# A change to a kernel

A Trainium2 kernel in raw Bass. Each change is traced through the code before it is run; then its result is given, and at the end why.

## The inputs

From the reference program:

~~~python
kernel_name = 'mk_hybrid_d1_jaxref_r8_1a0f43'
~~~

The reference program's inputs, by name, type and shape:

~~~text
L0_attn_a_x: float32 [2, 1024, 256]
L0_attn_a_Wq: float32 [256, 256]
L0_attn_a_Wk: float32 [256, 256]
L0_attn_a_Wv: float32 [256, 256]
L0_attn_a_Wo: float32 [256, 256]
L0_attn_b_attn_norm_w: float32 [256]
L0_attn_b_Wq: float32 [256, 256]
L0_attn_b_Wk: float32 [256, 256]
L0_attn_b_Wv: float32 [256, 256]
L0_attn_b_conv_q: float32 [256, 4]
L0_attn_b_conv_k: float32 [256, 4]
L0_attn_b_conv_v: float32 [256, 4]
L0_attn_b_Wbeta: float32 [32, 256]
L0_attn_b_out_norm_w: float32 [256]
L0_attn_b_Wout: float32 [256, 256]
L0_attn_b_mlp_norm_w: float32 [256]
L0_attn_b_Wgate: float32 [704, 256]
L0_attn_b_Wup: float32 [704, 256]
L0_attn_b_Wdown: float32 [256, 704]
L0_ffn_w_up_q: int32 [1024, 256]
L0_ffn_w_up_scale: float32 [1024, 4]
L0_ffn_b_up: float32 [1024]
L0_ffn_w_up_lora_a: float32 [256, 16]
L0_ffn_w_up_lora_b: float32 [16, 1024]
L0_ffn_w_down_q: int32 [256, 1024]
L0_ffn_w_down_scale: float32 [256, 16]
L0_ffn_b_down: float32 [256]
L0_ffn_w_down_lora_a: float32 [1024, 16]
L0_ffn_w_down_lora_b: float32 [16, 256]
~~~

## The kernel

This version passes the check below. Parts that the changes do not touch are left out, as marked.

~~~python
import concourse.bass as bass
from concourse import mybir
from contextlib import ExitStack
F32 = mybir.dt.float32
BF16 = mybir.dt.bfloat16
I32 = mybir.dt.int32
ACT = mybir.ActivationFunctionType
ALU = mybir.AluOpType
AX = mybir.AxisListType
B, T, D = 2, 1024, 256
H, DK = 32, 8
W = 128
NB = T // W
BT = B * W
KT = D // 128
HH = D // 128
HPH = H // HH
FF = 1024
FT = FF // 128
RANK = 16
QBLK = 64
INTER = 704
IT = (INTER + 127) // 128
TAPS = 4
C = 4
NC_ = W // C
VH = 2
VR = DK // VH
PAIRS_K = [(i, j) for i in range(1, C) for j in range(i)]
PAIRS_Q = [(i, j) for i in range(C) for j in range(i + 1)]
NPK, NPQ = len(PAIRS_K), len(PAIRS_Q)
PIECE_PAIRS = [(0, 0), (0, 1), (1, 0), (1, 1), (0, 2), (2, 0)]
SROWS = DK * len(PIECE_PAIRS)
MROW = SROWS
PADROW = SROWS + 3
BIG = 1e30
LOG_EXP_SET = "natural_log_exp_and_others"
LN_EPS, RMS_EPS, L2_MIN2 = 1e-5, 1e-6, 1e-24
HALF = FT // 2
# ... lines 40 to 47 stand in the diff
    with ExitStack() as ctx:
        def sb(name, shape, dt=F32):
            return ctx.enter_context(nc.sbuf_tensor(name, shape, dt))
        def sem(name):
            return ctx.enter_context(nc.semaphore(name))
        q_pieces = nc.dram_tensor("q_pieces", (NB, 3, HH, 128, B, W), BF16, kind="Internal").ap()
        k_pieces = nc.dram_tensor("k_pieces", (3, HH, 128, B, W + T), BF16, kind="Internal").ap()
        lane_q = nc.dram_tensor("lane_q", (B, HH, 128, W), F32, kind="Internal").ap()
        lane_k = nc.dram_tensor("lane_k", (B, HH, 128, W), F32, kind="Internal").ap()
        lane_v = nc.dram_tensor("lane_v", (B, HH, 128, W), F32, kind="Internal").ap()
        lane_o = nc.dram_tensor("lane_o", (B, HH, 128, W), F32, kind="Internal").ap()
        ident = sb("ident", [128, 128])
        ones = sb("ones", [128, 128])
        head_sum = sb("head_sum", [128, 128])
        to_lanes = sb("to_lanes", [128, B * HH, 128])
        edge_mask_f = sb("edge_mask_f", [128, 2 * SUB])
        tri_mask_f = sb("tri_mask_f", [128, 2 * W])
        identb = sb("identb", [128, 128], BF16)
        edge_mask = sb("edge_mask", [128, 2 * SUB], BF16)
        tri_mask = sb("tri_mask", [128, 2 * W], BF16)
        stack_cols = sb("stack_cols", [128, 2])
        eps = sb("eps", [128, 6])
        wqkv_a = sb("wqkv_a", [128, KT, 3 * D])
        wo_a = sb("wo_a", [128, KT, D])
        wqkv_b = sb("wqkv_b", [128, KT, 3 * D])
        wbeta = sb("wbeta", [128, KT, B, 128])
        wout_b = sb("wout_b", [128, KT, D])
        wgu = sb("wgu", [128, KT, 2 * INTER])
        wdown_b = sb("wdown_b", [128, IT, D])
        norm_w = sb("norm_w", [128, 3, KT])
        conv_w = sb("conv_w", [128, 3, HH, TAPS])
# ... lines 79 to 113 left out
        q_stack = sb("q_stack", [128, 2, HPH, W], BF16)
        k_stack = sb("k_stack", [128, 2, HPH, 2 * W], BF16)
        v_ext = sb("v_ext", [128, B, 2, H, VE])
        mx = sb("mx", [128, NG, HPH])
        nmx = sb("nmx", [128, NG, HPH])
        mpieces = sb("mpieces", [128, NG, 5, HPH], BF16)
        m_rows = sb("m_rows", [3 * HPH, 2, W], BF16)
        probs = sb("probs", [128, 3, 2 * 2 * W])
        o_rows = tok_c[:].rearrange("p b d -> p (b d)")
        rden = sb("rden", [128, HPH])
# ... lines 124 to 150 left out
        quant_in = sem("quant_in")
        lora_in = sem("lora_in")
        lora_prod = sem("lora_prod")
        lora_added = sem("lora_added")
        consts_cast = sem("consts_cast")
        weights_scaled = sem("weights_scaled")
        zeroed = sem("zeroed")
        pad_out = sem("pad_out")
        x_loaded = sem("x_loaded")
        x_used = sem("x_used")
        vstep = sem("vstep")
        astep = sem("astep")
        gstep = sem("gstep")
        x_again = sem("x_again")
        vars_next = sem("vars_next")
        rstd_next = sem("rstd_next")
        tok_next_ready = sem("tok_next_ready")
        turned_next = sem("turned_next")
        feat_next = sem("feat_next")
        v_kept = sem("v_kept")
        vars_ready = sem("vars_ready")
        rstd_ready = sem("rstd_ready")
        tok_ready = sem("tok_ready")
        turned = sem("turned")
        feat_ready = sem("feat_ready")
        qkv_done = sem("qkv_done")
        piece1 = sem("piece1")
        rest1 = sem("rest1")
        piece2 = sem("piece2")
        piece3 = sem("piece3")
# ... lines 181 to 186 stand in the diff
        max_done = sem("max_done")
        mpieces_ready = sem("mpieces_ready")
        m_turned = sem("m_turned")
        m_copied = sem("m_copied")
        m_in = [sem("m_in0"), sem("m_in1")]
        scores2 = sem("scores2")
        exp_done = sem("exp_done")
        pv_done = sem("pv_done")
        o_copied = sem("o_copied")
        o_turned = sem("o_turned")
        o_scaled = sem("o_scaled")
        wo_done = sem("wo_done")
        x1_ready = sem("x1_ready")
        x1b_ready = sem("x1b_ready")
        hid_done = sem("hid_done")
        hid_ready = sem("hid_ready")
        ffn_done = sem("ffn_done")
        x2_ready = sem("x2_ready")
        z_ready = sem("z_ready")
        projb_done = sem("projb_done")
        raw_ready = sem("raw_ready")
        beta_ready = sem("beta_ready")
        beta_exp = sem("beta_exp")
        conv_ready = sem("conv_ready")
        silu_ready = sem("silu_ready")
        sq_ready = sem("sq_ready")
        ss_done = sem("ss_done")
        rn_ready = sem("rn_ready")
        unit_ready = sem("unit_ready")
        prod_ready = sem("prod_ready")
# ... lines 217 to 222 left out
        held = sem("held")
        scanned = sem("scanned")
        terms_ready = sem("terms_ready")
        o_ready = sem("o_ready")
        o_out = sem("o_out")
        o_in = sem("o_in")
        osq_ready = sem("osq_ready")
        oss_done = sem("oss_done")
        ors_ready = sem("ors_ready")
        on_ready = sem("on_ready")
        wout_done = sem("wout_done")
        y_ready = sem("y_ready")
        xy_ready = sem("xy_ready")
        var_c_ready = sem("var_c_ready")
        rstd_c_ready = sem("rstd_c_ready")
        tok_c_ready = sem("tok_c_ready")
        turned_c = sem("turned_c")
        feat_c_ready = sem("feat_c_ready")
        gu_done = sem("gu_done")
        gate_ready = sem("gate_ready")
        act_ready = sem("act_ready")
        mlp_half = sem("mlp_half")
        mlp_done = sem("mlp_done")
        x3_ready = sem("x3_ready")
        x3b_ready = sem("x3b_ready")
        hid_c_done = sem("hid_c_done")
        hid_c_ready = sem("hid_c_ready")
        ffn_c_half = sem("ffn_c_half")
        ffn_c_done = sem("ffn_c_done")
        out_ready = sem("out_ready")
# ... lines 253 to 259 stand in the diff
            (wqkv_a[:], a["wqkv_a"].rearrange("(k p) n -> p k n", p=128)),
            (wo_a[:], a["wo_a"].rearrange("(k p) n -> p k n", p=128)),
            (b_up[:], a["b_up"]),
            (b_dn[:], a["b_dn"].broadcast_to([128, D])),
            (conv_w[:], a["conv_w"]),
            (wqkv_b[:], a["wqkv_b"].rearrange("(k p) n -> p k n", p=128)),
            (wbeta[:], a["wbeta"].rearrange("(k p) b n -> p k b n", p=128)),
            (norm_w[:], a["norm_w"]),
            (wout_b[:], a["wout_b"].rearrange("(k p) n -> p k n", p=128)),
            (wgu[:], a["wgu"].rearrange("(k p) n -> p k n", p=128)),
        ]
        consts = [(ident[:], a["ident"]), (ones[:], a["ones"]), (head_sum[:], a["head_sum"]),
                  (to_lanes[:], a["to_lanes"]), (edge_mask_f[:], a["edge_mask"]),
                  (tri_mask_f[:], a["tri_mask"]), (stack_cols[:], a["stack_cols"]), (eps[:], a["eps"])]
        q_up = k_stack[:, 0].rearrange("p a b -> p (a b)").bitcast(I32)
        q_dn = k_stack[:, 1].rearrange("p a b -> p (a b)").bitcast(I32)
        s_up = lane_buf[:, 0:KT * FF]
        s_dn = lane_buf[:, KT * FF:KT * FF + FT * D]
        lora_a_up = sqk[0:RANK, 0, 0:D]
        lora_b_dn = sqk[0:RANK, 0, D:2 * D]
        lora_b_up = hid[0:RANK, 0:4, :].rearrange("p a b -> p (a b)")
        lora_a_dn = hid[0:RANK, 4:8, :].rearrange("p a b -> p (a b)")
        block = ctx.enter_context(nc.Block())
        def terms_of(engine, cs, steps=range(C)):
            qc = q_l[:].rearrange("p k (c i) -> p i c k", i=C)
            n_c = cs.stop - cs.start
            for i in steps:
                for v in range(VR):
                    engine.tensor_tensor(out_terms[:, v, :, i, 0:DK], state[:, cs, v, :, C], qc[:, i, cs, :], ALU.mult)
                last = engine.tensor_tensor(
                    out_terms[:, :, :, i, DK:DK + C],
                    mm_[:, i, :, cs].rearrange("p j (o c) -> p o c j", o=1).broadcast_to([128, VR, n_c, C]),
# ... lines 292 to 294 left out
        def _(sp):
# ... lines 296 to 301 left out
            for half in range(128 // QBLK):
                rows = slice(half * QBLK, (half + 1) * QBLK)
                for k in range(KT):
                    sp.dma_start(s_up[rows, k * FF:(k + 1) * FF],
                                 a["s_up"][2 * k + half:2 * k + half + 1, :].broadcast_to([QBLK, FF])
                                 ).then_inc(quant_in, 16)
                for k in range(FT):
                    sp.dma_start(s_dn[rows, k * D:(k + 1) * D],
                                 a["s_dn"][2 * k + half:2 * k + half + 1, :].broadcast_to([QBLK, D])
                                 ).then_inc(quant_in, 16)
            for dst, src in [(lora_a_up, a["lora_a_up"]), (lora_b_dn, a["lora_b_dn"]),
                             (lora_b_up, a["lora_b_up"]), (lora_a_dn, a["lora_a_dn"])]:
                sp.dma_start(dst, src).then_inc(lora_in, 16)
            sp.wait_ge(zeroed, 1)
            for p in range(3):
                for hh in range(HH):
                    sp.dma_start(k_pieces[p, hh, :, :, 0:W],
                                 q_stack[:, 0, 0:B, :]).then_inc(pad_out, 16)
            sp.wait_ge(pad_out, 16 * 3 * HH)
            sp.wait_ge(stack_init, 2)
            def load_x(n, after_c):
                if after_c:
                    sp.wait_ge(held, n - 1)
                sp.dma_start(x_next[:], x_v[bass.ds(n, 1)].rearrange("n p b d -> (n p) b d")).then_inc(x_loaded, 16)
            def load_residual(n):
                sp.wait_ge(x_used, n + 1)
                sp.dma_start(x_in[:], x_v[bass.ds(n, 1)].rearrange("n p b d -> (n p) b d")).then_inc(x_again, 16)
            def load_stacks(n, g):
                b, hh = divmod(g, HH)
                for r, (i, j) in enumerate(PIECE_PAIRS):
                    rows = slice(r * DK, (r + 1) * DK)
                    sp.dma_start(q_stack[rows, g % 2], q_pieces[bass.ds(n, 1), i, hh, :, b, :].rearrange(
                        "n (h d) t -> d (n h) t", d=DK)).then_inc(stacks_in[g % 2], 16)
# ... lines 335 to 343 stand in the diff
                    sp.dma_start(q_pieces[bass.ds(n, 1), p].rearrange("n h p b t -> p (n h) b t"),
                                 pieces[:, 0, p, :].rearrange("p (h b t) -> p h b t", h=HH, b=B)
                                 ).then_inc(pieces_out, 16)
                    for hh in range(HH):
                        sp.dma_start(k_pieces[p, hh, :, :, bass.ds(n * W + W, W)],
                                     pieces[:, 1, p, hh * BT:(hh + 1) * BT].rearrange("p (b t) -> p b t", b=B)
                                     ).then_inc(pieces_out, 16)
            def load_max(n, g):
                sp.wait_ge(m_copied, n * NG + g + 1)
                for j in range(3):
                    sp.dma_start(q_stack[MROW + j:MROW + j + 1, g % 2], m_rows[j * HPH:(j + 1) * HPH, g % 2, :]
                                 ).then_inc(m_in[g % 2], 16)
            def outputs_out(n):
                sp.wait_ge(o_ready, n + 1)
                sp.dma_start(lane_o.rearrange("b hh (h v) t -> (b hh h) (v t)", v=VR),
                             o_l.rearrange("p v c i -> p (v c i)")).then_inc(o_out, 16)
            def outputs_in(n, front):
                sp.wait_ge(o_out, n * 16 + 16)
                for hh in range(HH):
                    if hh and front:
                        sp.wait_ge(pieces_out, n * 144 + 432)
                    sp.dma_start(o_t[:, hh], lane_o[:, hh].rearrange("b p t -> p b t")).then_inc(o_in, 16)
            def to_lanes_dma(n, after_c):
                sp.wait_ge(unit_ready, n * 2 + 2)
                sp.wait_ge(silu_ready, n * 3 + 3)
                for s, dst in enumerate((lane_q, lane_k, lane_v)):
                    for hh in range(HH):
                        sp.dma_start(dst[:, hh].rearrange("b p t -> p b t"),
                                     conv[:, s, hh * BT:(hh + 1) * BT].rearrange("p (b t) -> p b t", b=B)
                                     ).then_inc(lanes_out, 16)
                sp.wait_ge(lanes_out, n * 96 + 96)
                if after_c:
                    sp.wait_ge(wout_done, n)
                for src, dst in ((lane_q, q_l), (lane_k, k_l)):
                    sp.dma_start(dst[:].rearrange("p k t -> p (k t)"),
                                 src.rearrange("b hh (h o d) t -> (b hh h) o (d t)", o=1, d=DK)
                                 .broadcast_to([B * H, VH, DK * W])).then_inc(lanes_in, 16)
                sp.dma_start(v_l[:].rearrange("p k t -> p (k t)"),
                             lane_v.rearrange("b hh (h v) t -> (b hh h) (v t)", v=VR)).then_inc(lanes_in, 16)
            def body(t, scan=True, following=True, front=True):
                n = t + 1
                if front:
                    load_x(t + 2, scan)
                if following:
                    for g in range(2):
                        load_max(n, g)
                    for g in range(2, NG):
                        sp.wait_ge(scores2, n * N_UNITS + (g - 1) * UPG)
                        load_stacks(n, g)
                    load_max(n, 2)
                if front:
                    pieces_to_dram(t + 2)
                if following:
                    load_max(n, 3)
                if scan:
                    outputs_out(t)
                    outputs_in(t, front)
                if front:
                    if not scan:
                        sp.wait_ge(pieces_out, (t + 2) * 144 + 144)
# ... lines 404 to 409 stand in the diff
                if scan:
                    sp.wait_ge(out_ready, t + 1)
                    sp.dma_start(out_v[bass.ds(t, 1)].rearrange("n p b d -> (n p) b d"), z_c[:]
                                 ).then_inc(out_stored, 16)
            load_x(0, False)
            load_residual(0)
            pieces_to_dram(0)
# ... lines 417 to 422 stand in the diff
            body(NB - 2, front=False)
            body(NB - 1, following=False, front=False)
            sp.wait_ge(out_stored, 16 * NB + 16)
        @block.gpsimd
        def _(pool):
            pool.memset(q_stack[:], 0.0).then_inc(zeroed, 1)
            pool.memset(v_ext[:], 0.0).then_inc(gstep, 1)
            pool.wait_ge(gstep, 1)
            pool.memset(v_ext[:, :, :, :, DK:DK + 1], 1.0).then_inc(zeroed, 1)
            pool.memset(raw[:], 0.0).then_inc(zeroed, 1)
            pool.memset(mpieces[:], 0.0).then_inc(zeroed, 1)
            pool.memset(tm[:], 0.0).then_inc(zeroed, 1)
            pool.memset(mm_[:], 0.0).then_inc(zeroed, 1)
            pool.memset(state[:], 0.0).then_inc(zeroed, 1)
            pool.sem_clear(gstep)
            steps = 0
            def done(ins):
                nonlocal steps
                steps += 1
                ins.then_inc(gstep, 1)
                pool.wait_ge(gstep, steps)
            def first_terms(n):
                pool.wait_ge(scanned, n + 1)
                terms_of(pool, slice(0, NC_ // 2)).then_inc(terms_ready, 1)
            def ffn_bias(n):
                pool.wait_ge(x1_ready, n + 1)
                pool.wait_ge(tok_ready, n * 3 + 2)
                for b in range(B):
                    last = pool.tensor_tensor(x1[:, b], x1[:, b], b_dn[:], ALU.add)
                last.then_inc(x1b_ready, 1)
# ... lines 453 to 460 left out
            def til(n):
# ... lines 462 to 464 left out
                for j in range(C):
                    for i in range(j, C):
                        dst = first[:, :, :, i, DK] if j == 0 else tmp_v[:, :, :, i]
                        last = pool.tensor_tensor(dst, tm[:, :, i, j:j + 1].broadcast_to([128, NC_, VR]),
# ... lines 469 to 475 left out
            def body(t, scan=True, following=True):
                nonlocal steps
                steps = 0
                if scan:
# ... lines 480 to 482 left out
                if scan:
# ... lines 484 to 488 left out
            body(-1, scan=False)
# ... lines 490 to 494 left out
        def _(act):
# ... lines 496 to 534 left out
                    act.copy(pieces[:, s, 0], bank[6 + s][:]).then_inc(piece1, 1)
            def piece_second(n):
                for s in range(2):
                    act.wait_ge(rest1, n * 2 + s + 1)
                    act.copy(pieces[:, s, 1], rest[:, s]).then_inc(piece2, 1)
            def values_keep(n):
                act.wait_ge(qkv_done, n * 3 + 3)
                act.copy(v_next[:].rearrange("p b d -> p (b d)"), bank[2][:]).then_inc(v_kept, 1)
            def values_out(n):
                act.wait_ge(v_kept, n + 1)
                for b in range(B):
                    last = act.copy(v_ext[:, b, 1, :, 0:DK], v_next[:, b].rearrange("p (h d) -> p h d", d=DK))
                last.then_inc(v_done, 1)
            def max_rows(n, g):
                act.wait_ge(m_turned, n * NG + g + 1)
                act.copy(m_rows[:, g % 2], bank_b[0:3 * HPH, 0:W]).then_inc(m_copied, 1)
            def exp_of(n, g, v):
                u = g * UPG + v
                act.wait_ge(scores2, n * N_UNITS + u + 1)
                act.activation(probs[:, u % 3], score_bank[u % 3][:], ACT.Exp,
                               scale=float(DK) ** -0.5).then_inc(exp_done, 1)
            def out_rows(n, g):
                act.wait_ge(pv_done, n * NG + g + 1)
                if g:
                    act.wait_ge(o_turned, n * NG + g)
                act.copy(o_rows, bank[5][:]).then_inc(o_copied, 1)
            def attention(n, after_c, front):
                for pair in range(NG // 2):
                    g = 2 * pair
                    if pair and front:
                        piece_second(n + 1)
# ... lines 566 to 574 stand in the diff
                        exp_of(n, g + 1, v)
                    out_rows(n, g + 1)
                    if pair == 0 and front:
                        turn_next(n + 1)
                        piece_first(n + 1, after_c)
                        values_keep(n + 1)
                done(act.copy(v_ext[:, :, 0, :, 0:DK], v_ext[:, :, 1, :, 0:DK]))
                if front:
                    values_out(n + 1)
                turn_a(n, 1)
            def ffn_start(n):
                norm_a(n, 1)
                turn_a(n, 2)
            def ffn(n, lo, hi):
                for i in range(lo, hi):
                    act.wait_ge(hid_done, n * FT + i + 1)
                    act.activation(hid[:, i, :], bank[1 + i % 2][:, 0:BT], ACT.Relu,
                                   bias=b_up[:, i:i + 1]).then_inc(hid_ready, 1)
            def norms_z(n):
                norm_a(n, 2)
                act.wait_ge(z_ready, n + 1)
                for b in range(B):
                    done(act.activation(sq[:], z[:, b], ACT.Square, accum_out=lnv[:, b:b + 1]))
                rsqrt(rstd[:], lnv[:], lnt[:], 1, 1.0 / D).then_inc(sq_rstd, 1)
            def beta_exp_of(n):
                act.wait_ge(projb_done, n * 4 + 1)
                act.activation(beta_l[:], bank[4][:, 0:W], ACT.Exp, scale=-1.0).then_inc(beta_exp, 1)
            def raw_of(n, s):
                act.wait_ge(projb_done, n * 4 + s + 2)
                for hh in range(HH):
# ... lines 605 to 650 left out
            def body(t, scan=True, following=True, front=True):
# ... lines 652 to 654 left out
                if scan:
                    hold(t)
                if following:
                    attention(n, scan, front)
                    ffn_start(n)
                    ffn(n, 0, 2)
                if scan:
# ... lines 662 to 664 left out
                if scan:
# ... lines 666 to 668 left out
                if scan:
# ... lines 670 to 677 left out
                if scan:
# ... lines 679 to 682 left out
                if scan:
# ... lines 684 to 686 left out
                if scan:
# ... lines 688 to 690 left out
                if scan:
                    gate_of(t, 4)
                if following:
                    silu_twice(n, 2)
                if scan:
                    gate_of(t, 5)
                nc.scalar.preload_act_table_set(LOG_EXP_SET)
                if following:
                    l2_norms(n)
                if scan:
                    norm_c(t)
                if following:
                    pairs_out(n)
                if scan:
                    turn_c(t, 2)
                    ffn_c(t, 0, FT)
                act.sem_clear(astep)
            act.wait_ge(consts_in, 16 * len(consts))
            act.wait_ge(weights_in, 16 * (len(plain) + IT))
            nc.scalar.preload_act_table_set(LOG_EXP_SET)
            norm_next(0)
            turn_next(0)
            piece_first(0, False)
            values_keep(0)
            values_out(0)
            piece_second(0)
            act.sem_clear(astep)
            body(-1, scan=False)
            with act.Fori(0, NB - 2) as t:
                body(t)
            body(NB - 2, front=False)
# ... lines 722 to 730 stand in the diff
            dve.wait_ge(consts_in, 16 * len(consts))
            dve.tensor_copy(identb[:], ident[:])
            dve.tensor_copy(edge_mask[:], edge_mask_f[:])
            dve.tensor_copy(tri_mask[:], tri_mask_f[:]).then_inc(consts_cast, 1)
            dve.wait_ge(quant_in, 16 * (2 + 2 * (KT + FT)))
            dve.scalar_tensor_tensor(out=w_up[:].rearrange("p k n -> p (k n)"), in0=q_up, scalar=-7.5,
                                     in1=s_up, op0=ALU.add, op1=ALU.mult)
            dve.scalar_tensor_tensor(out=w_dn[:].rearrange("p k n -> p (k n)"), in0=q_dn, scalar=-7.5,
                                     in1=s_dn, op0=ALU.add, op1=ALU.mult).then_inc(vstep, 1)
            dve.wait_ge(vstep, 1)
            dve.wait_ge(lora_prod, 1)
            for k in range(KT):
                for c in range(2):
                    w = w_up[:, k, c * 512:(c + 1) * 512]
                    dve.tensor_tensor(w, w, bank[2 * k + c][:], ALU.add)
            for k in range(FT // 2):
                w = w_dn[:, 2 * k:2 * k + 2, :].rearrange("p a n -> p (a n)")
                dve.tensor_tensor(w, w, bank[4 + k][:], ALU.add).then_inc(lora_added, 1)
            dve.wait_ge(weights_in, 16 * (len(plain) + IT))
            for k in range(KT):
                for w, i in ((wqkv_b[:, k], 0), (wbeta[:, k], 0), (wout_b[:, k], 1), (wgu[:, k], 2)):
                    last = dve.tensor_scalar(w, w, norm_w[:, i, k:k + 1], None, ALU.mult)
            last.then_inc(weights_scaled, 1)
            dve.wait_ge(zeroed, 7)
            dve.wait_ge(pad_out, 16 * 3 * HH)
            dve.tensor_scalar(q_stack[:], q_stack[:], stack_cols[:, 0:1], None, ALU.add).then_inc(stack_init, 1)
            dve.memset(k_stack[:], 0.0).then_inc(vstep, 1)
            dve.wait_ge(vstep, 2)
            dve.tensor_scalar(k_stack[:], k_stack[:], stack_cols[:, 1:2], None, ALU.add).then_inc(stack_init, 1)
            dve.sem_clear(vstep)
# ... lines 761 to 801 left out
            def max_unit(n, u):
                g, v = divmod(u, UPG)
                dve.wait_ge(scores1, n * N_UNITS + u + 1)
                dve.tensor_reduce(mx[:, g, 2 * v:2 * v + 2],
                                  bank[1 + u % 2][:, 0:2 * SPAN].rearrange("p (h k) -> p h k", h=2),
                                  AX.X, ALU.max).then_inc(max_done, 1)
            def max_piece(n, g, step, before):
                nm = nmx[:, g]
                if step == 0:
                    dve.wait_ge(max_done, n * N_UNITS + (g + 1) * UPG)
                    return mark(dve.tensor_scalar(nm, mx[:, g], -1.0, None, ALU.mult))
                dve.wait_ge(vstep, before)
                if step == 1:
                    return mark(dve.tensor_copy(mpieces[:, g, 0], nm))
                if step == 2:
                    return mark(dve.tensor_tensor(nm, nm, mpieces[:, g, 0], ALU.subtract))
                if step == 3:
                    return mark(dve.tensor_copy(mpieces[:, g, 1], nm))
                dve.tensor_tensor(mpieces[:, g, 2], nm, mpieces[:, g, 1], ALU.subtract).then_inc(mpieces_ready, 1)
                return None
            def out_scale(n, g):
# ... lines 823 to 826 left out
                dve.tensor_tensor(
                    tok[:, b, hh * 128:(hh + 1) * 128].rearrange("p (h d) -> p h d", d=DK), ov[:, :, 0:DK],
                    rden[:].rearrange("p (h o) -> p h o", o=1).broadcast_to([128, HPH, DK]),
# ... lines 830 to 836 left out
            def second_residual(n, after_c, front):
                dve.wait_ge(ffn_done, n + 1)
                dve.wait_ge(x1b_ready, n + 1)
                if after_c:
# ... lines 841 to 874 left out
            def units(n):
# ... lines 876 to 878 left out
            def products(n, hh):
# ... lines 880 to 883 left out
                at = 0
                for left, lo in ((kk, 1), (qq, 0)):
                    for i in range(lo, C):
                        m = i if lo else i + 1
                        for b in range(B):
                            last = dve.tensor_tensor(prodk[:, hh, b, at:at + m, :], kk[:, b, 0:m],
                                                     left[:, b, i:i + 1].broadcast_to([128, m, NC_]), ALU.mult)
                        at += m
                last.then_inc(prod_ready, 1)
            def inverse_head(n):
# ... lines 894 to 896 left out
                for i in range(C):
                    dve.tensor_scalar(tm[:, :, i, i], bc[:, :, i], -1.0, None, ALU.mult)
                for at, (i, j) in enumerate(PAIRS_K):
                    dve.scalar_tensor_tensor(out=pair_l[:, at, :], in0=pair_l[:, at, :], scalar=-1.0,
                                             in1=bc[:, :, i], op0=ALU.mult, op1=ALU.mult)
                for at, (i, j) in enumerate(PAIRS_Q):
                    dve.tensor_copy(mm_[:, i, j, :], pair_l[:, NPK + at, :])
                done(dve.tensor_copy(state[:, 0, :, :, C], state[:, NC_, :, :, C]))
            def inverse_rows(n):
                for i in range(1, C):
                    for j in reversed(range(i)):
                        at = PAIRS_K.index((i, j))
                        g = pair_l[:, at, :].rearrange("p (c o) -> p c o", o=1).broadcast_to([128, NC_, j + 1])
                        row = tm[:, :, i, 0:j + 1]
                        if j == i - 1:
                            done(dve.tensor_tensor(row, g, tm[:, :, j, 0:j + 1], ALU.mult))
                        else:
                            done(dve.tensor_tensor(tmp_t[:, :, 0:j + 1], g, tm[:, :, j, 0:j + 1], ALU.mult))
                            done(dve.tensor_tensor(row, row, tmp_t[:, :, 0:j + 1], ALU.add))
                dve.nop().then_inc(tm_ready, 1)
            def til_keys(n):
                dve.wait_ge(lanes_in, n * 48 + 48)
                kc = k_l[:].rearrange("p k (c i) -> p c i k", i=C)
                for j in range(C):
                    for i in range(j, C):
                        last = dve.tensor_tensor(
                            (k_til if j == 0 else tmp_k)[:, :, i, :],
                            tm[:, :, i, j:j + 1].broadcast_to([128, NC_, DK]), kc[:, :, j, :], ALU.mult)
                    done(last)
                    if j:
# ... lines 927 to 937 stand in the diff
                    out_scale(n, 1)
                if front and at == NEXT_AT[0]:
                    norm_next_vars(n + 1)
                if front and at == NEXT_AT[1]:
                    norm_next_apply(n + 1)
                if front and at == REST_AT:
                    rests_first(n + 1)
                if front and at == REST2_AT:
                    rests_second(n + 1)
                return before
            def scan(n, lo, hi, following, front):
                kc = k_l[:].rearrange("p k (c i) -> p c k i", i=C)
                if lo == 0:
                    dve.wait_ge(til_ready, n + 1)
                other = None
                for c in range(lo, hi):
                    at = mark(dve.tensor_tensor(
                        first[:, c, :, :, 0:DK],
                        state[:, c, :, :, C].rearrange("p v (o k) -> p v o k", o=1).broadcast_to([128, VR, C, DK]),
                        k_til[:, c:c + 1].broadcast_to([128, VR, C, DK]), ALU.mult))
                    if following:
                        other = between(n + 1, 4 * c, other, front)
                    dve.wait_ge(vstep, at)
                    at = mark(dve.tensor_reduce(u_l[:, c], first[:, c], AX.X, ALU.add))
                    if following:
                        other = between(n + 1, 4 * c + 1, other, front)
                    dve.wait_ge(vstep, at)
                    at = mark(dve.tensor_tensor(
                        state[:, c, :, :, 0:C],
                        u_l[:, c].rearrange("p v (o i) -> p v o i", o=1).broadcast_to([128, VR, DK, C]),
                        kc[:, c:c + 1].broadcast_to([128, VR, DK, C]), ALU.mult))
                    if following:
                        other = between(n + 1, 4 * c + 2, other, front)
                    dve.wait_ge(vstep, at)
                    at = mark(dve.tensor_reduce(state[:, c + 1, :, :, C], state[:, c], AX.X, ALU.add))
                    if following:
                        other = between(n + 1, 4 * c + 3, other, front)
                    dve.wait_ge(vstep, at)
# ... lines 976 to 981 left out
            def behind_scan(n, has_scan, following, front, other):
                at = 4 * NC_
                def next_part(count):
                    nonlocal at, other
                    for _ in range(count):
                        if following:
                            other = between(n + 1, at, other, front)
                        at += 1
                next_part(LAST_AT + 1 - at)
# ... lines 991 to 1040 left out
            def body(t, has_scan=True, following=True, front=True):
# ... lines 1042 to 1044 left out
                other = scan(t, AHEAD, NC_, following, front) if has_scan else None
                if following and not has_scan:
                    for at in range(4 * NC_):
                        other = between(n, at, other, front)
# ... lines 1049 to 1074 left out
                if following:
                    units(n)
# ... lines 1077 to 1087 left out
                if following:
# ... lines 1089 to 1091 left out
                    scan(n, 0, AHEAD, False, False)
# ... lines 1093 to 1106 left out
        def _(pe):
# ... lines 1108 to 1122 left out
            def turn(src, dst_bank):
                for k in range(KT):
                    for b in range(B):
                        at = (k * B + b) * W
                        last = pe.transpose(dst_bank[:, at:at + W], src[:, b, k * 128:(k + 1) * 128], ident[:])
# ... lines 1128 to 1165 left out
            def scores_max(n, g, lo, hi):
                if lo == 0:
                    pe.wait_ge(stacks_in[g % 2], (n * (NG // 2) + g // 2 + 1) * 16 * STACK_DMAS)
                for v in range(lo, hi):
                    u = g * UPG + v
                    if u >= 2:
                        pe.wait_ge(max_done, n * N_UNITS + u - 1)
                    pb = bank[1 + u % 2][:, 0:2 * SPAN]
                    edges = pb.rearrange("p (h k) -> p h k", h=2)
                    for e in range(2):
                        pe.matmul(edges[:, :, e * W:e * W + SUB], identb[:],
                                  edge_mask[:, e * SUB:(e + 1) * SUB].rearrange("p (o s) -> p o s", o=1)
                                  .broadcast_to([128, 2, SUB]), start=(e == 0), stop=False, skip_group_check=True)
                    for hp in range(2):
                        for s in range(W // SUB):
                            last = pe.matmul(pb[s * SUB:(s + 1) * SUB, hp * SPAN:(hp + 1) * SPAN],
                                             q_stack[:, g % 2, 2 * v + hp, s * SUB:(s + 1) * SUB],
                                             k_stack[:, g % 2, 2 * v + hp, s * SUB:s * SUB + SPAN],
                                             start=False, stop=True, skip_group_check=True)
                    last.then_inc(scores1, 1)
            def turn_max(n, g):
                pe.wait_ge(mpieces_ready, n * NG + g + 1)
                if g % 2:
                    pe.wait_ge(m_copied, n * NG + g)
                elif g:
                    pe.wait_ge(o_scaled, n * NG + g)
                pe.transpose(bank_b[0:5 * HPH, 0:W], mpieces[:, g].rearrange("p j h -> p (j h)"),
                             identb[:]).then_inc(m_turned, 1)
            def scores(n, u):
                g, v = divmod(u, UPG)
                if v == 0:
                    pe.wait_ge(m_in[g % 2], (n * (NG // 2) + g // 2 + 1) * 48)
                if u >= 3:
                    pe.wait_ge(exp_done, n * N_UNITS + u - 2)
                pb = score_bank[u % 3]
                pe.matmul(pb[:], identb[:], tri_mask[:].rearrange("p (o t) -> p o t", o=1)
                          .broadcast_to([128, 2, 2 * W]), start=True, stop=False, skip_group_check=True)
                for hp in range(2):
                    for kb in range(2):
                        at = (hp * 2 + kb) * W
                        last = pe.matmul(pb[:, at:at + W], k_stack[:, g % 2, 2 * v + hp, kb * W:(kb + 1) * W],
                                         q_stack[:, g % 2, 2 * v + hp, :], start=False, stop=True,
                                         skip_group_check=True)
                last.then_inc(scores2, 1)
            def values(n, u):
                g, v = divmod(u, UPG)
                pe.wait_ge(exp_done, n * N_UNITS + u + 1)
                if v == 0 and g:
                    pe.wait_ge(o_copied, n * NG + g)
                for hp in range(2):
                    b, h = divmod(2 * u + hp, H)
                    row, col = 32 * (h % 4), (h % HPH) // 4 * W
                    for kb in range(2):
                        last = pe.matmul(bank[5][row:row + VE, col:col + W], v_ext[:, b, kb, h, :],
                                         probs[:, u % 3, (hp * 2 + kb) * W:(hp * 2 + kb + 1) * W],
                                         start=(kb == 0), stop=(kb == 1))
                if v == UPG - 1:
                    last.then_inc(pv_done, 1)
            def turn_out(n, g):
                pe.wait_ge(o_copied, n * NG + g + 1)
                if g % 2 == 0:
                    pe.wait_ge(m_copied, n * NG + g + 2)
                else:
                    pe.wait_ge(o_scaled, n * NG + g)
                for j in range(4):
                    last = pe.transpose(bank[0][:, j * W:(j + 1) * W], o_rows[:, j * W:(j + 1) * W], ident[:])
                last.then_inc(o_turned, 1)
# ... lines 1233 to 1238 stand in the diff
                    scores_max(n, g + 1, 0, MAX_TURN_AT)
                    turn_max(n, g)
                    scores_max(n, g + 1, MAX_TURN_AT, UPG)
                    if pair == 0:
                        pe.wait_ge(v_done, n + 1)
                        if after_c:
                            pe.wait_ge(out_stored, n * 16)
                    u0, u1 = 2 * pair * UPG, (2 * pair + 2) * UPG
# ... lines 1247 to 1258 stand in the diff
                        if u == u0 + UPG + 5 and pair == 0 and front:
                            turn_next(n + 1)
                    if pair == 0 and front:
                        queries_keys(n + 1)
                    turn_out(n, g + 1)
                    if pair == 0 and front:
                        values_in(n + 1)
                turn_a(n, 1)
                to_tokens(bank[1], f, wo_a, [(k, 128) for k in range(KT)]).then_inc(wo_done, 1)
            def ffn_up(n, lo, hi):
                if lo == 0:
                    turn_a(n, 2)
                    pe.wait_ge(x1_ready, n + 1)
                for i in range(lo, hi):
                    if i >= 2:
                        pe.wait_ge(hid_ready, n * FT + i - 1)
                    for k in range(KT):
                        last = pe.matmul(bank[1 + i % 2][:, 0:BT], w_up[:, k, i * 128:(i + 1) * 128],
                                         f[:, k], start=(k == 0), stop=(k == KT - 1))
                    last.then_inc(hid_done, 1)
            def ffn_down(n):
                pe.wait_ge(hid_ready, n * FT + FT)
                to_tokens(bank[3], hid, w_dn, [(k, 128) for k in range(FT)]).then_inc(ffn_done, 1)
            def beta_in(n):
                for b in range(B):
                    for k in range(KT):
                        last = pe.matmul(bank[4][:, 0:W], wbeta[:, k, b, :], feat[:, k, b, :],
                                         start=(b == 0 and k == 0), stop=(b == B - 1 and k == KT - 1))
                last.then_inc(projb_done, 1)
            def delta_in(n):
# ... lines 1289 to 1356 left out
            def body(t, scan=True, following=True, front=True):
                n = t + 1
                if following:
                    attention(n, scan, front)
                    ffn_up(n, 0, HALF)
                if scan:
# ... lines 1363 to 1365 left out
                if scan:
# ... lines 1367 to 1369 left out
                if scan:
# ... lines 1371 to 1377 left out
                if scan:
# ... lines 1379 to 1382 left out
                if scan:
# ... lines 1384 to 1387 left out
                if scan:
# ... lines 1389 to 1396 left out
            body(-1, scan=False)
# ... lines 1398 to 1401 left out
def kernel(**inputs):
# ... lines 1403 to 1434 left out
    lanes = np.zeros((128, B * HH, B * HH, HPH, VH), np.float32)
    for s in range(B * HH):
        lanes[:, s, s] = (p[:, None] // DK == np.arange(HPH)[None])[:, :, None]
# ... lines 1438 to 1443 left out
    cols[PADROW, 0] = 1
# ... lines 1445 to 1449 left out
    ar["pad_row"] = pad
    ar["zero_rows"] = np.zeros((3, HPH, W), ml_dtypes.bfloat16)
# ... lines 1452 to 1461 left out
~~~

## The check

Each version is built for the chip and then run in the instruction-level simulator with its race detector on. The run must end, and the outputs must be finite and agree with the reference within bounds. A version can fail by a data race, a semaphore race, a deadlock, NaN or inf, wrong values, a read of memory that it has not written, or a refusal by the build. The simulator fills memory that was never written with NaN and refuses most reads of bytes that still belong to an earlier tile.

## Change 1, to the kernel above

~~~diff
--- before.py
+++ after.py
@@ -40,8 +40,7 @@
 SUB = 32
 SPAN = W + SUB
 VE = 16
-MAX_TURN_AT = 4
-TURN_AT = 2
+MAX_TURN_AT = 6
 UPG = HPH // 2
 NG = B * HH
 def layer_program(nc, a):
@@ -181,6 +180,7 @@
         v_done = sem("v_done")
         pieces_out = sem("pieces_out")
         stacks_in = [sem("stacks_in0"), sem("stacks_in1")]
+        pad_in = sem("pad_in")
         stack_init = sem("stack_init")
         sq_rstd = sem("sq_rstd")
         scores1 = sem("scores1")
@@ -253,7 +253,7 @@
         out_stored = sem("out_stored")
         inner = [(i, min(128, INTER - 128 * i)) for i in range(IT)]
         N_UNITS = B * H // 2
-        STACK_DMAS = 2 * len(PIECE_PAIRS) + 2
+        STACK_DMAS = 2 * len(PIECE_PAIRS) + 1
         x_v = a["x"].rearrange("b (n p) d -> n p b d", p=W)
         out_v = a["out"].rearrange("b (n p) d -> n p b d", p=W)
         plain = [
@@ -335,9 +335,11 @@
                     sp.dma_start(k_stack[rows, g % 2], k_pieces[j, hh, :, b, bass.ds(n * W, 2 * W)].rearrange(
                         "(h d) t -> d h t", d=DK)).then_inc(stacks_in[g % 2], 16)
                 sp.dma_start(q_stack[MROW:MROW + 3, g % 2], a["zero_rows"]).then_inc(stacks_in[g % 2], 16)
-                sp.dma_start(k_stack[PADROW:PADROW + 1, g % 2],
-                             a["pad_row"][:, bass.ds(n * W, 2 * W)].rearrange("a (o t) -> a o t", o=1)
-                             .broadcast_to([1, HPH, 2 * W])).then_inc(stacks_in[g % 2], 16)
+            def load_pad(n):
+                for ring in range(2):
+                    sp.dma_start(k_stack[PADROW:PADROW + 1, ring],
+                                 a["pad_row"][:, n * W:(n + 2) * W].rearrange("a (o t) -> a o t", o=1)
+                                 .broadcast_to([1, HPH, 2 * W])).then_inc(pad_in, 16)
             def pieces_to_dram(n):
                 sp.wait_ge(piece3, n * 2 + 2)
                 for p in range(3):
@@ -404,6 +406,8 @@
                     for g in range(2):
                         sp.wait_ge(scores2, n * N_UNITS + (g + 3) * UPG)
                         load_stacks(t + 2, g)
+                    if not scan:
+                        load_pad(1)
                     load_residual(t + 2)
                 if following:
                     to_lanes_dma(n, scan)
@@ -417,6 +421,7 @@
             sp.wait_ge(pieces_out, 144)
             for g in range(2):
                 load_stacks(0, g)
+            load_pad(0)
             body(-1, scan=False)
             with sp.Fori(0, NB - 2) as t:
                 body(t)
@@ -566,9 +571,9 @@
                     max_rows(n, g)
                     for v in range(UPG):
                         exp_of(n, g, v)
-                        if v == TURN_AT:
+                        if v == 0:
                             max_rows(n, g + 1)
-                        if v == TURN_AT and pair == 0 and front:
+                        if v == 2 and pair == 0 and front:
                             norm_next(n + 1)
                     out_rows(n, g)
                     for v in range(UPG):
@@ -722,9 +727,10 @@
             body(NB - 1, following=False, front=False)
         AHEAD = 4
         AHEAD = 4
-        MAX_AT = [16 + k for k in range(2 * UPG)] + [96 + k for k in range(2 * UPG)]
-        PIECES_AT = [(0, 24, 1), (1, 32, 1), (2, 104, 1), (3, 112, 1)]
-        OUT_AT, NEXT_AT, REST_AT, REST2_AT = (66, 86), (37, 48), 91, 103
+        AHEAD = 4
+        MAX_AT = [16 + k // 2 for k in range(2 * UPG)] + [96 + k // 2 for k in range(2 * UPG)]
+        PIECES_AT = [(0, 20), (1, 24), (2, 100), (3, 104)]
+        OUT_AT, NEXT_AT, REST_AT, REST2_AT = (56, 80), (29, 40), 86, 92
         LAST_AT = 4 * NC_
         @block.vector
         def _(dve):
@@ -927,11 +933,12 @@
                         done(dve.tensor_tensor(k_til[:, :, j:C, :], k_til[:, :, j:C, :],
                                                tmp_k[:, :, j:C, :], ALU.add))
             def between(n, at, before, front):
-                for g, start, stride in PIECES_AT:
-                    if at in range(start, start + 5 * stride, stride):
-                        before = max_piece(n, g, (at - start) // stride, before)
-                if at in MAX_AT:
-                    max_unit(n, MAX_AT.index(at))
+                for g, start in PIECES_AT:
+                    if start <= at < start + 5:
+                        before = max_piece(n, g, at - start, before)
+                for u in range(N_UNITS):
+                    if MAX_AT[u] == at:
+                        max_unit(n, u)
                 if at == OUT_AT[0]:
                     out_scale(n, 0)
                 if at == OUT_AT[1]:
@@ -1233,6 +1240,8 @@
             def attention(n, after_c, front):
                 for pair in range(NG // 2):
                     g = 2 * pair
+                    if pair == 0:
+                        pe.wait_ge(pad_in, 64 if after_c else 32)
                     if pair and front:
                         pe.wait_ge(v_kept, n + 2)
                     scores_max(n, g, 0, UPG)
@@ -1247,12 +1256,11 @@
                     if pair and front:
                         pe.wait_ge(rest1, n * 2 + 4)
                     scores(n, u0)
+                    turn_max(n, g + 1)
                     scores(n, u0 + 1)
                     for u in range(u0 + 1, u1 + 1):
                         if u + 1 < u1:
                             scores(n, u + 1)
-                        if u == u0 + TURN_AT:
-                            turn_max(n, g + 1)
                         values(n, u - 1)
                         if u == u0 + UPG + 2:
                             turn_out(n, g)
~~~

### Trace

1. Hunks in order.
   - Constants: `MAX_TURN_AT` goes from 4 to 6, and `TURN_AT` is removed.
   - A semaphore `pad_in` is added.
   - `STACK_DMAS` goes from 14 to 13.
   - `load_stacks` loses the pad-row DMA. `load_pad(n)` writes `k_stack[PADROW]` in both rings.
   - SP body calls `load_pad(1)` when not `scan`, and the prologue calls `load_pad(0)`.
   - ACT: `max_rows(n, g + 1)` moves from v == 2 to v == 0. `norm_next` stays at v == 2.
   - DVE slots: `MAX_AT` packs two units per slot, `PIECES_AT` becomes 20, 24, 100, 104, and the `OUT_AT`, `NEXT_AT`, `REST_AT` and `REST2_AT` slots move.
   - `between` is rewritten for the new lists.
   - PE attention gets a wait on `pad_in`, and `turn_max(n, g + 1)` moves to directly after `scores(n, u0)`.

2. Sizes: HPH = 32 // 2 = 16, UPG = 8, NG = 4, N_UNITS = 2 * 32 // 2 = 32, PIECE_PAIRS has 6 entries, PADROW = 51.

3. `STACK_DMAS`. Does the wait match the increments? `load_stacks` now issues 6 q loads, 6 k loads and one `zero_rows` load, which is 13. PE waits for `(n * 2 + g // 2 + 1) * 16 * 13` per ring. Each ring gets two loads per block, so the counts agree.

4. `load_pad`. Is the pad row written before it is read, and not under a reader?
   - `load_pad(0)` follows `sp.wait_ge(stack_init, 2)`, so the DVE write of `k_stack` is complete.
   - Its two DMAs give `pad_in` 32, and PE waits for 32 in body(-1).
   - `load_pad(1)` follows `sp.wait_ge(scores2, n * N_UNITS + (g + 3) * UPG)` with n = 0 and g = 1, which is 32. All block 0 score matmuls have then completed. The scores1 matmuls precede them on PE, and the Trainium skill (TensorE page) states that matmuls complete in program order.
   - The next attention waits for 64, the full total of four DMAs.
   - The destination is one partition with free shape [16, 256]. The source is a slice with Python integers, 0:256 or 128:384, and is legal.
   - Block 2 and later reuse block 1's row. That needs `pad_row` to be constant past column W. Its construction is left out, so this is not settled.

5. DVE slots, first half. `MAX_AT` for k = 0..15 is `16 + k // 2`:
   - slot 16: units 0, 1
   - slot 17: units 2, 3
   - slot 18: units 4, 5
   - slot 19: units 6, 7
   - slot 20: units 8, 9
   - slot 21: units 10, 11
   - slot 22: units 12, 13
   - slot 23: units 14, 15

   Group 0 pieces start at 20, so step 0 is at 20, step 1 at 21, step 2 at 22, step 3 at 23 and step 4 at 24. Step 0 waits for `max_done` >= 8; units 0..7 are issued by slot 19, so that closes.

6. At slot 24 both group 0 step 4 and group 1 step 0 match. Does `before` get mixed? Group 0 is handled first, waits on its mark, and returns None. Group 1 step 0 does not use `before` and returns a fresh mark. It waits for `max_done` >= 16, and units 8..15 are issued by slot 23. This is sound if slot 23 is ever left.

7. When can PE supply units 14 and 15? PE program order in pair 0 is `scores_max(n, g, 0, UPG)` (units 0..7), `scores_max(n, g + 1, 0, MAX_TURN_AT)` (units 8..13 now), `turn_max(n, g)`, then `scores_max(n, g + 1, MAX_TURN_AT, UPG)` (units 14, 15). Each unit increments `scores1` by one. At the entry of `turn_max(0, 0)`, `scores1` reaches 14.

8. What does `turn_max(0, 0)` wait for? It runs `pe.wait_ge(mpieces_ready, n * NG + g + 1)`, which is 1. The increment is on the last `tensor_tensor` of `max_piece`, step 4, issued at slot 24.

9. What does DVE do in slot 23? `between` first issues step 3. It then reaches `MAX_AT[14] == 23` and calls `max_unit(0, 14)`, which runs `dve.wait_ge(scores1, 15)`. The value stands at 14, and the fifteenth increment is behind PE's `turn_max`. DVE cannot come to slot 24 to issue step 4. PE waits for `mpieces_ready` 1, and DVE waits for `scores1` 15.

10. Was the former order free of this cycle? Formerly PE offered units 0..11 before the turn. DVE took unit 11 at slot 27. At slot 28 the piece loop ran step 4 before unit 12. The new code would need step 4 ahead of unit 14, but puts it one slot behind. So the two constants no longer fit.

11. Can anything else release it? Printed increments of `mpieces_ready` and `scores1` are only those two. SP `load_max` waits for `m_copied`, and ACT `max_rows(0, 0)` waits for `m_turned`. Both depend on the blocked transpose. The case is met in body(-1): DVE runs `for at in range(4 * NC_)` with `between(n, at, other, front)` and n = 0, so slot 23 is passed on the first trip. No timing alters it.

12. Second half: units 16..31 take slots 96..103 and group 2 pieces take 100..104. Units 30, 31 at 103 precede step 4 at 104, with `turn_max(n, 2)` after unit 29. It is the same cycle again, later.

13. PE `turn_max(n, g + 1)` after `scores(n, u0)`: for g + 1 = 1 it waits for `m_copied` >= 1, which ACT gives in `max_rows(n, 0)` before its first exp. ACT then runs `exp_of` for v = 0, satisfied by `scores(n, u0)`, and `max_rows(n, 1)`. No cycle arises there.

14. Weighing. The pad-row reuse for later blocks is open but lies after the first block. The slot 23 wait against `turn_max` is certain in the first block on every schedule. It should be met first, with nothing wrong reaching an output before it. The forecast is a hang with PE on `mpieces_ready` and DVE on `scores1`.

Verdict before the run: it deadlocks (chance of passing: 3 in 100).

### Result

The version deadlocked.

~~~text
DeadlockException: Deadlock detected!
simulate(): machine quiescent with 64 timeline(s) still parked — deadlock:
  core 0 I-139: parked on SemWait { wait: SyncWait { sync_type: semaphore, id: 143, ant_name: Some("m_copied"), wait_mode: sem_ge_imm, wait_value: Some(1), wait_reg: None }, receive_overhead_ns: 0 }
  core 0 I-1836: parked on SemWait { wait: SyncWait { sync_type: semaphore, id: 139, ant_name: Some("scores1"), wait_mode: sem_ge_imm, wait_value: Some(15), wait_reg: None }, receive_overhead_ns: 7 }
  core 0 I-4020: parked on SemWait { wait: SyncWait { sync_type: semaphore, id: 141, ant_name: Some("mpieces_ready"), wait_mode: sem_ge_imm, wait_value: Some(1), wait_reg: None }, receive_overhead_ns: 29 }
[cut]
~~~

## Trying a fix

Steps 7 to 9 found it: `scores1` 15 is DVE at unit 14 and `mpieces_ready` 1 is PE's `turn_max(0, 0)`; the `m_copied` 1 wait fits SP's `load_max`. The list is cut. Slots before 24 hold 16 units, so `MAX_TURN_AT` must be 8, which also mends step 12.

~~~diff
--- before.py
+++ after.py
@@ -41,5 +41,5 @@
 SPAN = W + SUB
 VE = 16
-MAX_TURN_AT = 6
+MAX_TURN_AT = 8
 UPG = HPH // 2
 NG = B * HH
~~~

PE now offers all 16 units of a pair before `turn_max(n, g)`, so DVE passes slots 23 and 103 and issues step 4 at 24 and 104. The later `scores_max` call has an empty range and adds no increment. Each unit's `max_done` wait is met by earlier slots. The remaining risks are the reuse of block 1's pad row, whose construction is left out, and the moved slots that wait on other engines; both look likely to hold. Chance of passing: 84 in 100.

The patched version passed the check.

The run confirms that offering all 16 units before `turn_max(n, g)` cures the cycle in both halves; the patched version was not run on a chip. It gives up the change's split of group g + 1 around the turn: the second `scores_max` range is empty. "must be 8" holds only while the slots stay; issuing step 4 ahead of unit 14 in `between` is another place. The pass does not test the pad-row hunk alone.

## Why change 1 failed

The deciding rule comes from the code: two in-order streams must not each wait on an increment that stands later in the other. Before the change the slot order protected the turn, because the step that releases it was issued ahead of the first unit withheld behind it. A chip would hang too; the Trainium skill (Debugging Trainium Hangs) names unsatisfiable semaphore waits as a usual cause.

The trace in hindsight. Steps 7 to 9 decided it. Step 11 placed the `m_copied` waiters correctly as followers, and step 10's account of the former order recounts correctly. Step 4 left the reuse of block 1's pad row open because the row's construction is not printed; the patched version keeps `load_pad` and passes the check, so in the simulator the reuse holds within its bounds.

To carry over. When interleaved work is packed more tightly on one engine and a turn point moves on another, count the units offered before the turn and check that the step releasing the turn is issued before the first unit withheld behind it.
